# A change to a kernel

A Trainium2 kernel in raw Bass. Each change is traced through the code before it is run; then its result is given, and at the end why.

## The inputs

From the reference program:

~~~python
kernel_name = 'mk_xattn_ffn_d1_seqx_r8_4426e5'
~~~

The reference program's inputs, by name, type and shape:

~~~text
x: float32 [64, 128, 128]
ctx_1024: float32 [64, 120, 128]
mask_BxS2_bf0: bool [64, 120]
L0_xattn_Wq: float32 [128, 128]
L0_xattn_bq: float32 [128]
L0_xattn_Wk: float32 [128, 128]
L0_xattn_bk: float32 [128]
L0_xattn_Wv: float32 [128, 128]
L0_xattn_bv: float32 [128]
L0_xattn_Wo: float32 [128, 128]
L0_xattn_bo: float32 [128]
L0_ffn_Wr: float32 [8, 128]
L0_ffn_W1: float32 [8, 128, 512]
L0_ffn_b1: float32 [8, 512]
L0_ffn_W2: float32 [8, 512, 128]
L0_ffn_b2: float32 [8, 128]
~~~

## The kernel

This version passes the check below. Parts that the changes do not touch are left out, as marked.

~~~python
from contextlib import ExitStack
import concourse.bass as bass
from concourse import mybir
F32 = mybir.dt.float32
F32R = mybir.dt.float32r
U32 = mybir.dt.uint32
I32 = mybir.dt.int32
BF16 = mybir.dt.bfloat16
ALU = mybir.AluOpType
ACT = mybir.ActivationFunctionType
AX = mybir.AxisListType
P = 128
MASKED = -float(2**100)
EPS = 1e-5
class At:
    def __init__(self, pair, parity):
        self.pair, self.parity = pair, parity
# ... lines 18 to 20 left out
    def count(self, each, more=0):
        return self.pair * (2 * each) + (self.parity * each + more)
    def uses(self, each, more=0):
        return self.pair * each + (each + more)
def moe_attention(nc, x, ctx, mask, Wq, bq, Wk, bk, Wv, bv, Wo, bo, Wr, W1, b1, W2, b2, out):
    B, S, D = x.shape
    KL = ctx.shape[1]
    E, _, HID = W1.shape
# ... lines 29 to 37 stand in the diff
    NTOK = B * S
    TN = TB // P
    NT = (2 * NTOK + E * (TB - 1)) // TB
    REGION = NTOK + TB
    SPARE = E * REGION
    ROW = D + 4
    NOWHERE = 1 << 20
    NQ = B // TN
    SCALE = float(DH) ** -0.5
    N2 = 2 * S
    K2 = 2 * KL
    KW = 256
    with ExitStack() as st:
        sb = lambda name, shape, dt=F32: st.enter_context(nc.sbuf_tensor(name, shape, dt))
        sem = lambda name: st.enter_context(nc.semaphore(name))
        two = lambda name: [sem(f"{name}{k}") for k in range(2)]
        xres = sb("xres", [P, B, D])
        x2s = sb("x2s", [P, N2])
        ctxin = [sb(f"ctxin{k}", [KL, 2, D]) for k in range(2)]
        xn = [sb(f"xn{k}", [P, 2, D]) for k in range(2)]
        rows = [sb(f"rows{k}", [P, 2, 2, ROW]) for k in range(2)]
# ... lines 59 to 67 stand in the diff
        pt_all = [sb(f"pt{k}", [P, J, S]) for k in range(NP)]
        pt = [p[0:KL] for p in pt_all]
        mx = sb("mx", [P, 2, G, J])
        negm = [sb(f"negm{k}", [J * G * 2, 2, S], F32R) for k in range(2)]
        ots = [sb(f"ots{k}", [P, G, S]) for k in range(2)]
        rden = sb("rden", [P, G, J])
        on = sb("on", [P, H, DH])
# ... lines 75 to 88 stand in the diff
        ident = sb("ident", [P, P])
        wrT = sb("wrT", [P, E])
        wrraw = sb("wrraw", [E, D])
# ... lines 92 to 109 left out
        before = sb("before", [P, E], BF16)
# ... lines 111 to 135 left out
        bsb = sb("bsb", [P, E, HC + 1])
        wsp = sb("wsp", [P, 2, 2, HID], F32R)
        hid = sb("hid", [P, 2, HID])
        braw = hid[0:E * (HC + 1), 0, 0:P]
        b1tile = [sb(f"b1tile{k}", [P, HC]) for k in range(2)]
        b2tile = [sb(f"b2tile{k}", [P, 1]) for k in range(2)]
        idt = [sb(f"idt{k}", [P, TN], I32) for k in range(2)]
        idn = [sb(f"idn{k}", [P, TN], I32) for k in range(2)]
# ... lines 144 to 153 stand in the diff
        NY = 4
        wflat = flat(wsp, "p k w n").bitcast(F32).rearrange("p (k b d) -> p k b d", k=NY, b=TN)
        yin = [pt_all, [wflat[:, k] for k in range(NY)]]
        bank = [st.enter_context(nc.psum_tensor(f"bank{k}", [P, 512], F32)) for k in range(8)]
        wide = bank[0:3]
        scores = bank[3:5]
        heads = bank[5]
        small = bank[6:8]
        ysum = (bank[5], bank[7])
# ... lines 163 to 168 stand in the diff
        wr_T, prep2 = sem("wr_T"), sem("prep2")
# ... lines 170 to 177 stand in the diff
        ot_taken, ott_full, rc_done, on_done = sem("ot_taken"), sem("ott_full"), sem("rc_done"), sem("on_done")
        ont_full, ont_taken, wo_full, x1_done = sem("ont_full"), sem("ont_taken"), sem("wo_full"), sem("x1_done")
        x2t_full, x2t_taken, rl_full, rl_taken = sem("x2t_full"), sem("x2t_taken"), sem("rl_full"), sem("rl_taken")
        top_max, top_sub, top_exp, top_chain, routed = (sem(k) for k in ("top_max", "top_sub", "top_exp", "top_chain", "routed"))
        pos_full, pos_taken, pos_chain, pos_done, hot_done, kept = (
            sem(k) for k in ("pos_full", "pos_taken", "pos_chain", "pos_done", "hot_done", "kept"))
        scat, rows2, ids_done = two("scat"), sem("rows2"), sem("ids_done")
        zrow_done, spare_done, b_in = sem("zrow_done"), sem("spare_done"), sem("b_in")
        wraw_in, wsplit, wsave = sem("wraw_in"), sem("wsplit"), sem("wsave")
        cnt_full, tables, tail_done = sem("cnt_full"), sem("tables"), sem("tail_done")
        x_tile, w1_tile, w2_tile, y_out = two("x_tile"), two("w1_tile"), two("w2_tile"), two("y_out")
        xt_full, xt_hi, xt_lo, id_done, idn_done = (sem(k) for k in ("xt_full", "xt_hi", "xt_lo", "id_done", "idn_done"))
        h_full, h_hi, h_val, h_lo = sem("h_full"), sem("h_hi"), sem("h_val"), sem("h_lo")
        yt_full, yt_taken, yr_full, yr_taken = sem("yt_full"), sem("yt_taken"), sem("yr_full"), sem("yr_taken")
        y_in, fin_a, fin_b = [sem(f"y_in{k}") for k in range(4)], sem("fin_a"), sem("fin_b")
# ... lines 193 to 195 left out
        maskd = nc.dram_tensor("maskd", (B, KL), F32R, kind="Internal").ap()
        out_done = sem("out_done")
# ... lines 198 to 214 left out
        def alone(eng, semaphore, value):
            if not isinstance(value, int):
                value = eng.to_reg(value)
                eng.wait_ge(ident_done, 2)
            eng.wait_ge(semaphore, value)
# ... lines 220 to 223 left out
        def exists(s, back):
            return s is None or 0 <= s + back < NCH
        block = st.enter_context(nc.Block())
        @block.sync
        def _(sp):
            def load_x(c):
                sp.dma_start(xres[:, bass.ds(c.count(2), 2), :],
                             x[bass.ds(c.count(2), 2), :, :].rearrange("b s d -> s b d")).then_inc(x_in[c.parity], 16)
# ... lines 232 to 234 left out
            for k, b in enumerate((bq, bk)):
                sp.dma_start(brow[:, k, :], b.rearrange("(a n) -> a n", a=1).to_broadcast([2, D])).then_inc(w_in, 16)
            sp.dma_start(wrraw[:, :], Wr).then_inc(w_in, 16)
            sp.dma_start(masku[:, :], mask).then_inc(mask_in, 16)
            sp.dma_start(braw[0:E * HC, :], b1.rearrange("e (c p) -> (e c) p", p=P)).then_inc(b_in, 16)
            sp.dma_start(braw[E * HC:E * HC + E, :], b2).then_inc(b_in, 16)
            sp.dma_start(bvb[:, :], bv.rearrange("(a n) -> a n", a=1).to_broadcast([P, D])).then_inc(w_in2, 16)
            sp.dma_start(bob[:, :], bo.rearrange("(a n) -> a n", a=1).to_broadcast([P, D])).then_inc(w_in2, 16)
            def load_ctx(c):
                sp.dma_start(ctxin[c.parity][:, :, :],
                             ctx[bass.ds(c.count(2), 2), :, :].rearrange("b s d -> s b d")).then_inc(ctx_in[c.parity], 16)
# ... lines 246 to 249 left out
            sp.dma_start(maskd.bitcast(F32), maskf[:, :].bitcast(F32)).then_inc(mask_dram, 16)
            sp.wait_ge(mask_dram, 16)
            sp.wait_ge(zrow_done, 2)
            sp.dma_start(xd[SPARE:SPARE + TB, :].rearrange("(p n) w -> p n w", p=P), zrows[:, :, :]).then_inc(spare_done, 16)
            def slot(s, n):
                if n in WSLOTS:
                    e = WSLOTS[n]
                    if e >= 1:
                        sp.wait_ge(wsplit, 2 * e)
# ... lines 259 to 264 stand in the diff
                    load_x(s + 4)
# ... lines 266 to 299 stand in the diff
            slots(sp, slot)
            sp.wait_ge(tables, 1)
            for e in range(E):
                row = sp.value_load(tab_t[0:1, e:e + 1], min_val=0, max_val=SPARE - TB)
                sp.dma_start(xd[bass.ds(row, TB), :].rearrange("(p n) w -> p n w", p=P), zrows[:, :, :]).then_inc(tail_done, 16)
# ... lines 305 to 311 left out
            def step(t, n):
                ahead = range(0, 4) if n == -1 else (3,)
                for d in ahead:
                    if has(n, d - 1):
                        em = expert(t + (d - 1))
                    if has(n, d):
                        f = t + d
                        e = expert(f)
                        row = sp.value_load(tab_r[0:1, bass.ds(f.count(1), 1)], min_val=0, max_val=SPARE)
# ... lines 321 to 323 left out
                        sp.dma_start(xrow[f.parity][:, :, :],
                                     xd[bass.ds(row, TB), :].rearrange("(p n) w -> p n w", p=P)).then_inc(x_tile[f.parity], 16)
                        if third(n, d):
                            sp.wait_ge(h_full, f.count(HC, -HC))
                        sp.dma_start(wtile[f.parity][:, :, 0, :].bitcast(F32),
                                     wd.bitcast(F32)[bass.ds(e, 1)].rearrange("a p (k w n) -> (a p) k w n", k=2, w=2)[:, :, 0, :]).then_inc(w1_tile[f.parity], 16)
                    if has(n, d - 1):
# ... lines 331 to 333 left out
                        sp.dma_start(wtile[m.parity][:, :, 1, :].bitcast(F32),
                                     wd.bitcast(F32)[bass.ds(em, 1)].rearrange("a p (k w n) -> (a p) k w n", k=2, w=2)[:, :, 1, :]).then_inc(w2_tile[m.parity], 16)
                    if has(n, d):
                        if third(n, d):
                            sp.wait_ge(h_val, f.count(HC, -HC))
                        sp.dma_start(b1tile[f.parity][:, :], bsb[:, bass.ds(e, 1), 0:HC].rearrange("p a c -> p (a c)")).then_inc(w1_tile[f.parity], 16)
                    if has(n, d - 1):
                        if third(n, d - 1):
                            sp.wait_ge(yt_taken, m.count(1, -1))
                        sp.dma_start(b2tile[m.parity][:, :], bsb[:, bass.ds(em, 1), HC:HC + 1].rearrange("p a c -> p (a c)")).then_inc(w2_tile[m.parity], 16)
# ... lines 344 to 347 left out
            def load_y(k, q):
                for i in range(2):
                    sp.dma_start(yin[i][k][:, :, :],
                                 yd[bass.ds(q * TB + i * NTOK, TB), :].rearrange("(b t) d -> t b d", t=P)).then_inc(y_in[k], 16)
# ... lines 352 to 358 left out
        def _(pool):
            g = nc.gpsimd
            g.memset(ident[:, :], 0.0).then_inc(ident_done, 1)
            pool.wait_ge(ident_done, 1)
# ... lines 363 to 369 stand in the diff
            for k in range(2):
                g.memset(vs[k][:, :, :, DH:DH + 1], 1.0).then_inc(vs_zero, 1)
            g.memset(trif[:, :], 1.0).then_inc(kept, 1)
# ... lines 373 to 377 left out
            g.memset(zrows[:, :, D:D + 1].bitcast(I32), NOWHERE).then_inc(zrow_done, 1)
            for k in range(2):
                g.memset(rows[k][:, :, :, D:ROW], 0.0).then_inc(kept, 1)
            g.iota(eidx[:, :], [[1, E]], base=0, channel_multiplier=0, allow_small_or_imprecise_dtypes=True).then_inc(kept, 1)
            g.iota(region[:, :], [[REGION, E]], base=0, channel_multiplier=0, allow_small_or_imprecise_dtypes=True).then_inc(kept, 1)
            g.iota(idf[:, :], [[S, 2], [NTOK, 2]], base=0, channel_multiplier=1, allow_small_or_imprecise_dtypes=True).then_inc(kept, 1)
            g.iota(thr[:], [[0, E], [TB, NTOK // TB]], base=0, channel_multiplier=0, allow_small_or_imprecise_dtypes=True).then_inc(kept, 1)
            g.iota(tix[:], [[1, NT], [0, E]], base=0, channel_multiplier=0, allow_small_or_imprecise_dtypes=True).then_inc(kept, 1)
            pool.wait_ge(kept, 9)
            def slot(s, n):
                if exists(n, 2):
# ... lines 389 to 391 left out
                    alone(pool, lnx_done, c.count(1, 1))
                    for b in range(2):
                        xb = xres[:, bass.ds(c.count(2, b), 1), :]
                        last = g.tensor_tensor(xb, xb, bob[:, :].rearrange("p (a d) -> p a d", a=1), ALU.add)
                    last.then_inc(xbo_done, 1)
                if exists(n, 2):
# ... lines 398 to 404 stand in the diff
                if n in WSLOTS:
                    e = WSLOTS[n]
                    pool.wait_ge(wraw_in, 32 * (e + 1))
                    if e >= 1:
                        pool.wait_ge(wsave, 16 * e)
                    g.tensor_scalar(wsp[:, 0], hid[:], 1.0, 0.0, ALU.mult, ALU.add).then_inc(wsplit, 1)
                    pool.wait_ge(wsplit, 2 * e + 1)
                    g.tensor_tensor(wsp[:, 1], hid[:], wsp[:, 0], ALU.subtract).then_inc(wsplit, 1)
                if exists(n, -1):
# ... lines 414 to 416 left out
                    g.tensor_scalar(rw[:, :, 1, 0:D], rw[:, :, 0, 0:D], 1.0, 0.0, ALU.mult, ALU.add).then_inc(rows2, 1)
                    g.tensor_scalar(rw[:, :, :, D:D + 1].bitcast(I32).rearrange("p b k a -> p (b k a)"), idf[:, :], 1.0, 0.0, ALU.mult, ALU.add).then_inc(rows2, 1)
                    alone(pool, rows2, r.count(3, 2))
                    g.tensor_scalar(idf[:, :], idf[:, :], 1.0, float(N2), ALU.mult, ALU.add).then_inc(rows2, 1)
# ... lines 421 to 429 left out
            def keep_places(t, n, d):
# ... lines 431 to 435 left out
                g.tensor_copy(idt[f.parity][:, :], xrow[f.parity][:, :, D:D + 1].bitcast(I32).rearrange("p n a -> p (n a)")).then_inc(id_done, 1)
# ... lines 437 to 457 left out
        def _(dve):
            v = nc.vector
            chain = [0]
            def link(ins):
                chain[0] += 1
                ins.then_inc(dve_chain, 1)
                dve.wait_ge(dve_chain, chain[0])
            def put(ins):
                chain[0] += 1
                ins.then_inc(dve_chain, 1)
            def settle():
                dve.wait_ge(dve_chain, chain[0])
            def normalise(m, first):
                s, k = m
                src = small[0][:, :].rearrange("p (h r) -> p h r", h=H)
# ... lines 473 to 475 left out
                v.reciprocal(rden[:].rearrange("p g j -> p (g j)"), src[:, :, DH]).then_inc(rc_done, 1)
# ... lines 477 to 479 left out
                v.tensor_tensor(on[:], src[:, :, 0:DH],
                                rden[:].rearrange("p g (j a) -> p (g j) a", a=1).to_broadcast([P, H, DH]),
                                ALU.mult).then_inc(on_done, 1)
            def residual(m):
# ... lines 484 to 486 left out
                xb = xres[:, bass.ds(s.count(2, k), 1), :].rearrange("p a d -> p (a d)")
                v.tensor_tensor(xb, small[1][:, 0:D], xb, ALU.add).then_inc(x1_done, 1)
            def slot(s, n):
# ... lines 490 to 492 left out
                def lower_qk():
                    if not exists(n, 2):
# ... lines 495 to 507 stand in the diff
                        return
                    dve.wait_ge(ln_chain, (s + 3).count(LN, 3 + k))
                    if k == 0:
                        v.tensor_scalar(nve[:, :], ve[:, :], -0.5, None, ALU.mult)
                        last = v.tensor_scalar(vbits[:, :], ve[:, :].bitcast(I32), 1, None, ALU.logical_shift_right)
                    elif k == 1:
                        last = v.tensor_scalar(ys[0][:, :].bitcast(I32), vbits[:, :], -1.0, float(0x5F3759DF), ALU.mult, ALU.add)
                    elif k % 3 == 2:
                        last = v.tensor_tensor(yy[:, :], ys[(k - 2) // 3 % 2][:, :], ys[(k - 2) // 3 % 2][:, :], ALU.mult)
# ... lines 517 to 523 left out
                def route(k):
# ... lines 525 to 529 left out
                    elif k == 1:
                        dve.wait_ge(top_exp, r.count(1, 1))
                        v.tensor_reduce(tsum[:, :], tope[:], op=ALU.add, axis=AX.X).then_inc(top_chain, 1)
# ... lines 533 to 542 left out
                    elif k == 4:
                        dve.wait_ge(top_chain, r.count(6, 4))
                        v.tensor_tensor(rows[r.parity][:, :, :, D + 1], tope[:, :, 0:2],
                                        tinv[:].rearrange("p (b a) -> p b a", a=1).to_broadcast([P, 2, 2]),
                                        ALU.mult).then_inc(routed, 1)
# ... lines 548 to 585 left out
                def norm_x1():
                    if exists(n, -1):
# ... lines 588 to 591 left out
                        if exists(n, -3):
                            dve.wait_ge(scat[m.parity], m.uses(64, -64))
# ... lines 594 to 607 left out
                if exists(n, 3):
                    f = s + 3
                    dve.wait_ge(x_in[f.parity], f.uses(16))
# ... lines 611 to 623 left out
                if todo:
                    alone(dve, ln_chain, (s + 3).count(LN, 1))
                    for b, src in todo:
                        last = v.bn_aggr(mv[:, b, :], stats[:, b, :])
                    last.then_inc(ln_chain, 1)
                if todo:
                    dve.wait_ge(ln_chain, (s + 3).count(LN, 2))
                    v.tensor_scalar(ve[:, :], mv[:, :, 1], EPS, None, ALU.add).then_inc(ln_chain, 1)
                newton(0)
                newton(1)
                newton(2)
# ... lines 635 to 641 stand in the diff
                    if u < 4:
                        newton(2 * u + 3)
                    if u in (0, 7):
# ... lines 645 to 653 left out
                if exists(n, 1):
                    dve.wait_ge(nm_full, c.count(1, 1))
                    nsrc = small[0][0:J * G * 2, 0:S]
                    v.tensor_scalar(negm[k][:, 0, :], nsrc, -1.0, None, ALU.mult).then_inc(nm_split, 1)
                    dve.wait_ge(nm_split, c.count(2, 1))
                    v.scalar_tensor_tensor(negm[k][:, 1, :], nsrc, -1.0, negm[k][:, 0, :], ALU.mult, ALU.subtract).then_inc(nm_split, 1)
                if exists(n, -1):
# ... lines 661 to 671 left out
                    v.tensor_tensor(topd[:], top[:], top[:, :, 0:1].to_broadcast([P, 2, E]), ALU.subtract).then_inc(top_sub, 1)
# ... lines 673 to 675 left out
            put(v.memset(mv[:], 1.0))
            for k in range(2):
                put(v.memset(xcT[k][:, N2 + K2:N2 + KW], 0.0))
            link(v.memset(stats[:], 1.0))
            dve.wait_ge(ident_done, 2)
# ... lines 681 to 700 stand in the diff
            dve.wait_ge(w_in2, 32)
            dve.wait_ge(bo_done, 3)
            v.tensor_tensor(bob[:, :], bank[4][:, 0:D], bob[:, :], ALU.add).then_inc(bo_done, 1)
# ... lines 704 to 710 stand in the diff
            dve.wait_ge(wr_T, 2)
            put(v.tensor_copy(bsb[:, :, 0:HC], small[0][:, E:E + E * HC].rearrange("p (e c) -> p e c", e=E)))
            put(v.tensor_copy(bsb[:, :, HC:HC + 1], small[0][:, E + E * HC:2 * E + E * HC].rearrange("p (e a) -> p e a", a=1)))
            v.tensor_copy(wrT[:, :], small[0][:, 0:E]).then_inc(prep, 1)
            dve.wait_ge(kept, 9)
            put(v.tensor_copy(tri[:, :], trif[:, :]))
            put(v.memset(ones[:, :], 1.0))
            link(v.memset(before[:, :], 0.0))
# ... lines 719 to 736 left out
            v.tensor_tensor(tab_t[:, :], cnt[:, :], region[0:1, :], ALU.add).then_inc(tables, 1)
            def lower(t, c):
                dve.wait_ge(h_val, t.count(HC, c + 1))
                v.tensor_tensor(hhl[:, 1, c, :], hid[:, c % 2, :], hhl[:, 0, c, :], ALU.subtract).then_inc(h_lo, 1)
            def lower_x(t):
                dve.wait_ge(xt_hi, t.count(1, 1))
                v.tensor_tensor(xTl[t.parity], bank[4][:, :], xTh[t.parity], ALU.subtract).then_inc(xt_lo, 1)
            def step(t, n):
                if n == -1:
                    lower_x(t + 1)
                for c in range(HC):
# ... lines 748 to 751 left out
                    if c == 2 and has(n, -1):
                        p = t + -1
                        dve.wait_ge(yr_full, p.count(1, 1))
                        if third(n, -1):
                            dve.wait_ge(y_out[p.parity], p.uses(64, -64))
                        dve.wait_ge(idn_done, p.count(1, 1))
                        v.tensor_tensor(yrow[p.parity][:], bank[6][:, :].rearrange("p (n d) -> p n d", n=TN),
                                        shn[p.parity][:].rearrange("p (n a) -> p n a", a=1).to_broadcast([P, TN, D]), ALU.mult).then_inc(yr_taken, 1)
                if has(n, 0):
# ... lines 761 to 763 left out
                    v.tensor_scalar(yT[:, :], ysum[t.parity][:, :], b2tile[t.parity][:, 0:1], None, ALU.add).then_inc(yt_taken, 1)
            tiles(dve, step)
            def combine(k, it):
                q = it * NY + k
                dve.wait_ge(y_in[k], it * 32 + 32)
                for i, done in enumerate((fin_a, fin_b)):
# ... lines 770 to 772 left out
                    v.tensor_tensor(xb, yin[i][k][:, :, :], xb, ALU.add).then_inc(done, 1)
# ... lines 774 to 777 left out
        def _(act):
            a = nc.scalar
            act.wait_ge(w_in, 7 * 16)
            for raw, halves in ((1, wk2), (0, wq2)):
# ... lines 782 to 793 stand in the diff
                    if t >= NP or n != 0:
                        act.wait_ge(pv_done, s.count(8, t - NP + 1))
                    a.activation(pt[t % NP][:].rearrange("p j q -> p (j q)"), scores[t % 2][0:KL, :], ACT.Exp,
# ... lines 797 to 802 stand in the diff
                    if t < 7:
# ... lines 804 to 813 stand in the diff
                        act.wait_ge(v_full, c.count(1, 1))
                        if n is None or n >= 1:
                            act.wait_ge(pv_done, s.count(8))
                        a.activation(vs[c.parity][:, :, :, 0:DH].rearrange("p b h d -> p (b h) d"),
                                     small[0][0:KL, 0:2 * D].rearrange("p (b h d) -> p (b h) d", b=2, h=H), ACT.Copy).then_inc(v_taken, 1)
                    if t == 2 and exists(n, 2):
                        f = s + 2
                        act.wait_ge(tx_full, f.count(1, 1))
                        if n is None or n >= 0:
                            act.wait_ge(hl_done, s.count(1, 1))
                            act.wait_ge(v_full, s.count(1, 1))
                        a.activation(xcT[f.parity][:, 0:N2 + K2], small[1][:, 0:N2 + K2], ACT.Copy).then_inc(tx_taken, 1)
                    if t == 6 and exists(n, 0):
                        take_on(s, 0)
                    if t == 6 and exists(n, -1):
# ... lines 829 to 831 left out
                        a.activation(x2s[:, :], small[0][:, 0:N2], ACT.Copy).then_inc(x2t_taken, 1)
# ... lines 833 to 837 left out
            def take_heads(s, b, n):
# ... lines 839 to 841 left out
                a.activation(ots[b][:].rearrange("p g q -> p (g q)"), heads[:, :], ACT.Copy).then_inc(ot_taken, 1)
            def take_on(s, k):
# ... lines 844 to 848 left out
                a.activation(onT[:, :], small[1][:, 0:S], ACT.Copy).then_inc(ont_taken, 1)
            slots(act, slot)
            def upper_x(t, n, d):
                f = t + d
                act.wait_ge(xt_full, f.count(1, 1))
                if third(n, d):
                    act.wait_ge(h_full, f.count(HC, -HC))
                a.activation(xTh[f.parity], bank[4][:, :], ACT.Copy).then_inc(xt_hi, 1)
            def step(t, n):
# ... lines 858 to 860 left out
                for c in range(HC):
                    if has(n, 1):
                        if c == 0:
                            act.wait_ge(w1_tile[f.parity], f.uses(32))
                        bias = b1tile[f.parity][:, c:c + 1]
                        act.wait_ge(h_full, f.count(HC, c + 1))
                        a.activation(hhl[:, 0, c, :], bank[c][:, :], ACT.Gelu, bias=bias).then_inc(h_hi, 1)
                        if c >= 2 or n != -1:
                            act.wait_ge(h_lo, f.count(HC, c - 1))
                        a.activation(hid[:, c % 2, :], bank[c][:, :], ACT.Gelu, bias=bias).then_inc(h_val, 1)
# ... lines 871 to 873 left out
            with act.Fori(0, NQ) as q:
                act.wait_ge(fin_b, q + 1)
                act.dma_start(out[bass.ds(q * TN, TN), :, :].rearrange("b s d -> s b d"),
                              xres[:, bass.ds(q * TN, TN), :]).then_inc(out_done, 16)
            act.wait_ge(out_done, 16 * NQ)
        @block.tensor
        def _(pe):
            t_ = nc.tensor
            pe.wait_ge(ident_done, 2)
            pe.wait_ge(w_in, 7 * 16)
            pe.wait_ge(b_in, 32)
            t_.transpose(small[0][:, 0:E], wrraw[:, :], ident[0:E, 0:E]).then_inc(wr_T, 1)
            nb = E * (HC + 1)
            t_.transpose(small[0][:, E:E + nb], braw[:, :], ident[0:nb, 0:nb]).then_inc(wr_T, 1)
            pe.wait_ge(w_in2, 32)
# ... lines 889 to 921 stand in the diff
                elif n != -1:
                    pe.wait_ge(on_done, (c + -1).count(2))
                for b in range(2):
                    last = t_.matmul(small[0][0:KL, b * D:(b + 1) * D],
                                     xcT[c.parity][:, N2 + b * KL:N2 + (b + 1) * KL], wraw[:, 2, :], start=True, stop=True)
                last.then_inc(v_full, 1)
            def turn_heads(s, k):
                pe.wait_ge(ot_taken, s.count(2, k + 1))
                for g in range(G):
                    last = t_.transpose(small[0][:, g * P:(g + 1) * P], ots[k % 2][:, g, :], ident[:, :])
                last.then_inc(ott_full, 1)
            def turn_on(s, k):
                pe.wait_ge(on_done, s.count(2, k + 1))
                t_.transpose(small[1][:, 0:S], on[:].rearrange("p h d -> p (h d)"), ident[:, :]).then_inc(ont_full, 1)
# ... lines 936 to 958 stand in the diff
                if g == 0 and not (n == 0 and b == 0):
                    pe.wait_ge(ot_taken, s.count(2, b))
                for j in range(J):
                    last = t_.matmul(heads[R * j:R * j + R, g * S:(g + 1) * S], vs[s.parity][:, b, G * g + j, :],
                                     pt[t % NP][:, j, :], start=True, stop=True, tile_position=(0, R * j))
# ... lines 964 to 975 stand in the diff
                    turn_on(s, -1)
                if exists(n, 0):
                    by_key(s, 0, n)
                    by_key(s, 1, n)
                if exists(n, -1):
                    project_out(s, -1)
                for t in range(8):
                    if exists(n, 0):
# ... lines 984 to 991 stand in the diff
                        pe.wait_ge(ctx_in[f.parity], f.uses(16))
                        if exists(n, -1):
                            pe.wait_ge(x1_done, s.count(2, 0))
                        elif n != -2:
                            pe.wait_ge(tx_taken, n + 2)
                        for b in range(2):
                            t_.transpose(small[1][:, b * S:(b + 1) * S], xn[f.parity][:, b, :], ident[:, :])
# ... lines 999 to 1008 stand in the diff
                            pe.wait_ge(tx_taken, s.count(1, 3))
                        else:
                            pe.wait_ge(x1_done, s.count(2, 0) if exists(n, -1) else 2 * NCH)
# ... lines 1012 to 1014 left out
                        for b in range(2):
                            dst = small[1][:, 16 + b * E:16 + (b + 1) * E]
                            t_.matmul(dst, tri[:, :], taken[:, b, :], start=True, stop=False)
# ... lines 1018 to 1041 left out
                    if exists(n, 1) and t == 7:
                        pe.wait_ge(w_free, c.count(8, 8))
# ... lines 1044 to 1049 left out
                        t_.transpose(small[0][0:J * G * 2, 0:S], mx[:].rearrange("p b g j -> p (b g j)"), ident[:, :]).then_inc(nm_full, 1)
# ... lines 1051 to 1132 left out
~~~

## The check

Each version is built for the chip and then run in the instruction-level simulator with its race detector on. The run must end, and the outputs must be finite and agree with the reference within bounds. A version can fail by a data race, a semaphore race, a deadlock, NaN or inf, wrong values, a read of memory that it has not written, or a refusal by the build. The simulator fills memory that was never written with NaN and refuses most reads of bytes that still belong to an earlier tile. The race detector takes semaphore waits and drains, with what follows from them, as order. Queue order serves between TensorE's matmuls and transposes, except in the row-tile case below; on another engine it does not order a compute instruction's write after an earlier compute instruction's read, whatever the distance. It also counts as data races, when nothing orders them, two engines on one PSUM bank and 32-partition quadrant, reads included; two matmuls from different row tiles of one tiling mode into one bank and quadrant; and two Pool instructions in which different Q7 cores both read or both write the same 16 partitions, the cores being counted from each operand's start partition. A wait on an engine's compute instruction covers its earlier compute instructions. Most reads of SBUF or PSUM bytes last written under another tensor's name are refused, padding included.

## Change 1, to the kernel above

~~~diff
--- before.py
+++ after.py
@@ -29,9 +29,8 @@
     H, DH = 16, 8
     G, J = 4, 4
     R = 32
-    MSK, MHI, MLO = 31, 3, 7
-    KIND = 4
-    UNITS, PROJ = 9, 5
+    MHI, MLO, MSK = 24, 25, 26
+    BQ = (1, 2, 0, 1, 2, 0, 1, 0)
     NCH = B // 2
     HC = HID // P
     TB = 512
@@ -59,9 +58,11 @@
         xcT = [sb(f"xcT{k}", [P, N2 + KW]) for k in range(2)]
         xcTh = [sb(f"xcTh{k}", [P, N2 + KW], F32R) for k in range(2)]
         xcTl = [sb(f"xcTl{k}", [P, N2 + KW], F32R) for k in range(2)]
-        comp = sb("comp", [P, 4, KW], F32R)
-        dense = [sb(f"dense{k}", [P, G, 2, KW], F32R) for k in range(2)]
-        blk = [sb(f"blk{k}", [P, G, J, 2, KW], F32R) for k in range(2)]
+        comp = [sb(f"comp{k}", [P, N2 + KW], F32R) for k in ("hi", "lo")]
+        qs = [sb(f"qs{k}", [P, 2, G, S], F32R) for k in range(2)]
+        ks = [sb(f"ks{k}", [P, G, K2], F32R) for k in range(2)]
+        qb = [sb(f"qb{k}", [P, 2, G, J, S], F32R) for k in range(2)]
+        kb = [sb(f"kb{k}", [P, G, J, K2], F32R) for k in range(2)]
         vs_all = [sb(f"vs{k}", [P, 2, H, R]) for k in range(2)]
         vs = [v[0:KL] for v in vs_all]
         NP = 4
@@ -75,14 +76,18 @@
         onT = sb("onT", [P, S])
         wq2 = [sb(f"wq{k}", [P, D], F32R) for k in ("hi", "lo")]
         wk2 = [sb(f"wk{k}", [P, D], F32R) for k in ("hi", "lo")]
+        selq = [sb(f"selq{k}", [P, G, J, R], F32R) for k in ("hi", "lo")]
+        selk = [sb(f"selk{k}", [P, G, J, R], F32R) for k in ("hi", "lo")]
         wraw = sb("wraw", [P, 4, D])
         brow = sb("brow", [2, 2, D])
         augw = sb("augw", [2, D], F32R)
-        aug = [sb(f"aug{k}", [P, D], F32R) for k in "qk"]
+        bias = [sb(f"bias{k}", [P, D], F32R) for k in "qk"]
+        augk = sb("augk", [P, J, R], F32R)
+        augx = [sb(f"augx{k}", [P, KW], F32R) for k in range(2)]
         ones2 = sb("ones2", [P, N2], F32R)
         masku = sb("masku", [B, KL], mask.dtype)
         maskf = sb("maskf", [B, KL], F32R)
-        rowsel = [sb(f"rowsel{k}", [P, 1]) for k in "qk"]
+        qcol = sb("qcol", [P, 1])
         bvb = sb("bvb", [P, D])
         bvT = sb("bvT", [P, P])
         bob = sb("bob", [P, D])
@@ -144,10 +149,10 @@
         sht = [sb(f"sht{k}", [P, TN]) for k in range(2)]
         shn = [sb(f"shn{k}", [P, TN]) for k in range(2)]
         flat = lambda t, spec: t[:].rearrange(f"{spec} -> p ({spec[2:]})")
-        kflat = [blk[k][:].rearrange("p g j w n -> p (g j w n)") for k in range(2)]
+        kflat = [flat(kb[k], "p g j n") for k in range(2)]
         wtile = [kflat[k][:, 0:4 * HID].rearrange("p (k w n) -> p k w n", k=2, w=2) for k in range(2)]
         xTh, xTl = ([kflat[k][:, 4 * HID + i * TB:4 * HID + (i + 1) * TB] for k in range(2)] for i in range(2))
-        hhl = kflat[0][:, 4 * HID + 2 * TB:4 * HID + 2 * TB + 2 * HC * TB].rearrange("p (k c t) -> p k c t", k=2, c=HC)
+        hhl = flat(qb[0], "p b g j q").rearrange("p (k c t) -> p k c t", k=2, c=HC)
         xrow = [rows[k][:].rearrange("p a b w -> p (a b) w") for k in range(2)]
         yT = flat(ots[0], "p g q")
         yrow = [vs_all[0][:, k].rearrange("p h r -> p (h r)").rearrange("p (n d) -> p n d", n=TN) for k in range(2)]
@@ -163,6 +168,7 @@
         w_in, w_in2 = sem("w_in"), sem("w_in2")
         x_in, ctx_in = two("x_in"), two("ctx_in")
         mask_in, mask_f, mask_dram = sem("mask_in"), sem("mask_f"), sem("mask_dram")
+        mask_row = two("mask_row")
         ident_done, pool_done, bo_done = sem("ident_done"), sem("pool_done"), sem("bo_done")
         wst_hi, vs_zero = sem("wst_hi"), sem("vs_zero")
         prep = sem("prep")
@@ -170,8 +176,9 @@
         lnx_done, ln2_done, ln_chain, dve_chain = sem("lnx_done"), sem("ln2_done"), sem("ln_chain"), sem("dve_chain")
         tx_full, tx_taken, hi_done, hl_done, xbo_done = (sem(k) for k in ("tx_full", "tx_taken", "hi_done", "hl_done", "xbo_done"))
         w_full, w_free = sem("w_full"), sem("w_free")
-        comp_hi, comp_lo, drow_set = sem("comp_hi"), sem("comp_lo"), sem("drow_set")
-        drow, blks, mrow = two("drow"), two("blks"), two("mrow")
+        comp_full, comp_hi, comp_lo = sem("comp_full"), sem("comp_hi"), sem("comp_lo")
+        unit_full, unit_free = sem("unit_full"), sem("unit_free")
+        qblk, kblk, mrow = two("qblk"), two("kblk"), two("mrow")
         v_full, v_taken = sem("v_full"), sem("v_taken")
         mx_done, nm_full, nm_split = sem("mx_done"), sem("nm_full"), sem("nm_split")
         b_full, exp_done, pv_done = sem("b_full"), sem("exp_done"), sem("pv_done")
@@ -259,6 +266,14 @@
                     sp.dma_start(hid[:, 0, :], W1[e]).then_inc(wraw_in, 16)
                     sp.dma_start(hid[:, 1, :].rearrange("p (c n) -> p c n", c=HC),
                                  W2[e].rearrange("(c p) n -> p c n", p=P)).then_inc(wraw_in, 16)
+                if exists(n, 2):
+                    c = s + 2
+                    if n is None or n >= 0:
+                        sp.wait_ge(unit_full, s.count(4, 2))
+                    if n is not None and n < 0:
+                        sp.wait_ge(prep, 1)
+                    sp.dma_start(augx[c.parity][2:3, 0:K2].bitcast(F32).rearrange("a (b k) -> a b k", b=2),
+                                 maskd.bitcast(F32)[bass.ds(c.count(2), 2), :].rearrange("(a b) k -> a b k", a=1)).then_inc(mask_row[c.parity], 16)
                 if exists(n, 4):
                     if exists(n, 2):
                         sp.wait_ge(lnx_done, s.count(1, 3))
@@ -266,34 +281,23 @@
                 if exists(n, 3) and (n is None or n >= -1):
                     sp.wait_ge(tx_full, s.count(1, 2))
                     load_ctx(s + 3)
-                if exists(n, 2):
-                    c = s + 2
-                    k = c.parity
-                    if n is None or n >= 0:
-                        sp.wait_ge(b_full, s.count(8, 8))
-                    else:
-                        sp.wait_ge(drow_set, 4)
-                    sp.dma_start(dense[k][MSK:P:R, :, 1, 0:K2].bitcast(F32),
-                                 maskd.bitcast(F32)[bass.ds(c.count(2), 2), :].rearrange("(a c b) k -> a c (b k)", a=1, c=1)
-                                 .to_broadcast([J, G, K2])).then_inc(drow[k], 16)
-                    sp.wait_ge(comp_lo, c.count(1, 1))
-                    for part, src in enumerate((comp[:, 1:4:2, :], comp[:, 1:3, :], comp[:, 0:4:3, :])):
-                        for g in range(G):
-                            sp.dma_start(dense[k][part:P:KIND, g].bitcast(F32),
-                                         src[R * g:R * g + R].bitcast(F32)).then_inc(drow[k], 16)
-                    sp.wait_ge(drow[k], c.uses(16 * (1 + 3 * G)))
-                    if n is not None and n < 0:
-                        sp.wait_ge(pool_done, 2)
-                    for j in range(J):
-                        sp.dma_start(blk[k][R * j:R * j + R, :, j].bitcast(F32).rearrange("p g w n -> p g (w n)"),
-                                     dense[k][R * j:R * j + R].bitcast(F32).rearrange("p g w n -> p g (w n)")).then_inc(blks[k], 16)
                 if exists(n, 1):
                     c = s + 1
+                    for ready, dense, blocks, done in ((2, ks, kb, kblk), (4, qs, qb, qblk)):
+                        sp.wait_ge(unit_free, c.count(4, ready))
+                        if n is not None and n < 1:
+                            sp.wait_ge(pool_done, 4)
+                        for j in range(J):
+                            src, dst = (x[c.parity][R * j:R * j + R] for x in (dense, blocks))
+                            if blocks is qb:
+                                src, dst = src.rearrange("p b g q -> p (b g) q"), dst.rearrange("p b g j q -> p (b g) j q")
+                            sp.dma_start(dst[:, :, j, :].bitcast(F32), src.bitcast(F32)).then_inc(done[c.parity], 16)
                     sp.wait_ge(nm_split, c.count(2, 2))
-                    for half, row in enumerate((MHI, MLO)):
-                        for b in range(2):
-                            sp.dma_start(blk[c.parity][row:row + 1, :, :, 0, b * S:(b + 1) * S].bitcast(F32).rearrange("a g j q -> a (g j) q"),
-                                         negm[c.parity][b * G * J:(b + 1) * G * J, half, :].bitcast(F32)).then_inc(mrow[c.parity], 16)
+                    sp.wait_ge(qblk[c.parity], c.uses(64))
+                    for half in range(2):
+                        row = MHI + half
+                        sp.dma_start(qb[c.parity][row:row + 1].rearrange("a b g j q -> a (b g j) q").bitcast(F32),
+                                     negm[c.parity][:, half, :].bitcast(F32)).then_inc(mrow[c.parity], 16)
                 if n in WSLOTS:
                     sp.wait_ge(wsplit, 2 * (WSLOTS[n] + 1))
                     sp.dma_start(wd[WSLOTS[n]].bitcast(F32), wsp[:].rearrange("p k w n -> p (k w n)").bitcast(F32)).then_inc(wsave, 16)
@@ -363,7 +367,8 @@
             g.affine_select(out=ident[:, :], in_=ident[:, :], compare_op=ALU.not_equal, fill=1.0, base=0,
                             pattern=[[-1, P]], channel_multiplier=1).then_inc(ident_done, 1)
             for k in range(2):
-                g.memset(blk[k][:].bitcast(F32), 0.0).then_inc(pool_done, 1)
+                g.memset(kb[k][:, :, :, :].bitcast(F32), 0.0).then_inc(pool_done, 1)
+                g.memset(qb[k][:].bitcast(F32), 0.0).then_inc(pool_done, 1)
             for k in range(2):
                 g.memset(vs[k][:], 0.0).then_inc(vs_zero, 1)
             pool.wait_ge(vs_zero, 2)
@@ -398,7 +403,7 @@
                     k = c.parity
                     pool.wait_ge(tx_taken, c.count(1, 1))
                     if n is None or n >= 0:
-                        alone(pool, w_full, s.count(UNITS, 1))
+                        alone(pool, comp_full, s.count(1, 1))
                     g.tensor_scalar(xcTh[k][:, :], xcT[k][:, :], 1.0, 0.0, ALU.mult, ALU.add).then_inc(hi_done, 1)
                     alone(pool, hi_done, c.count(1, 1))
                     g.tensor_tensor(xcTl[k][:, :], xcT[k][:, :], xcTh[k][:, :], ALU.subtract).then_inc(hl_done, 1)
@@ -495,13 +500,13 @@
                         return
                     f = s + 2
                     dve.wait_ge(comp_hi, f.count(1, 1))
-                    v.tensor_tensor(comp[:, 0:4:2, :], wide[PROJ % 3][:, :].rearrange("p (w n) -> p w n", w=2),
-                                    comp[:, 1:4:2, :], ALU.subtract).then_inc(comp_lo, 1)
+                    if n != -2:
+                        dve.wait_ge(unit_full, c.count(4, 4))
+                    v.tensor_tensor(comp[1][:, :], wide[2][:, :], comp[0][:, :], ALU.subtract).then_inc(comp_lo, 1)
                 def best(u):
                     b, gg = divmod(u, G)
-                    i = u + (u >= PROJ)
-                    dve.wait_ge(w_full, c.count(UNITS, u + 2 + (u >= PROJ and exists(n, 2))))
-                    v.tensor_reduce(mx[:, b, gg, :], wide[i % 3][:, 0:J * KL].rearrange("p (j k) -> p j k", j=J),
+                    dve.wait_ge(w_full, c.count(8, u + 1))
+                    v.tensor_reduce(mx[:, b, gg, :], wide[BQ[u]][:, 0:J * KL].rearrange("p (j k) -> p j k", j=J),
                                     op=ALU.max, axis=AX.X).then_inc(w_free, 1)
                 def newton(k):
                     if not todo:
@@ -635,7 +640,7 @@
                 if exists(n, 1) and (n is None or n >= 0):
                     dve.wait_ge(nm_full, c.count(1))
                 for u in range(8):
-                    if u == PROJ:
+                    if u == 7:
                         lower_qk()
                     if exists(n, 1):
                         best(u)
@@ -681,20 +686,20 @@
             slot(At(-2, 1), -3)
             dve.wait_ge(mask_in, 16)
             v.tensor_copy(maskf[:, :], masku[:, :]).then_inc(mask_f, 1)
-            put(v.memset(ones2[:].bitcast(F32), 0.0))
-            for k in range(2):
-                put(v.memset(aug[k][:].bitcast(F32), 0.0))
+            for t in (ones2, *bias, augk, *selq, *selk, augx[0], augx[1]):
+                put(v.memset(t[:].bitcast(F32), 0.0))
+            dve.wait_ge(ident_done, 2)
+            put(v.tensor_reduce(qcol[:, :], ident[:, MSK:P:R], op=ALU.add, axis=AX.X))
             settle()
             put(v.memset(ones2[0:2, :].bitcast(F32), 1.0))
             for k in range(2):
-                put(v.memset(dense[k][:].bitcast(F32), 1.0))
-            dve.wait_ge(ident_done, 2)
-            put(v.tensor_reduce(rowsel[0][:, :], ident[:, MSK:P:R], op=ALU.add, axis=AX.X))
-            put(v.tensor_reduce(rowsel[1][:, :], ident[:, KIND - 1:P:KIND], op=ALU.add, axis=AX.X))
-            settle()
-            for k in range(2):
-                v.tensor_scalar(dense[k][:, :, 0], dense[k][:, :, 0].bitcast(F32), rowsel[0][:, 0:1], MASKED, ALU.mult, ALU.mult).then_inc(drow_set, 1)
-                v.tensor_scalar(dense[k][:, :, 1], dense[k][:, :, 1].bitcast(F32), rowsel[1][:, 0:1], None, ALU.mult).then_inc(drow_set, 1)
+                put(v.memset(augx[k][0:3, :].bitcast(F32), 1.0))
+            wide_rows = ident[:, :].rearrange("p (g j d) -> p g j d", g=G, j=J)
+            for select, kinds in zip((*selq, *selk), ((0, 1), (2,), (0, 2), (1,))):
+                for kind in kinds:
+                    put(v.tensor_copy(select[:, :, :, DH * kind:DH * kind + DH], wide_rows))
+            put(v.tensor_copy(augk[0:3, :, MHI:MLO + 1], ident[0:3, 0:1].rearrange("p (j r) -> p j r", j=1).to_broadcast([3, J, 2])))
+            put(v.tensor_scalar(augk[0:3, :, MSK:MSK + 1], ident[0:3, 2:3].rearrange("p (j r) -> p j r", j=1).to_broadcast([3, J, 1]), MASKED, None, ALU.mult))
             dve.wait_ge(w_in, 7 * 16)
             dve.wait_ge(bo_done, 1)
             v.tensor_copy(bvT[:, :], bank[3][:, 0:P]).then_inc(bo_done, 1)
@@ -704,7 +709,7 @@
             settle()
             for k in range(2):
                 link(v.tensor_scalar(augw[:, :], brow[:, k, :], ident[0:2, 1:2], None, ALU.mult))
-                link(v.tensor_tensor(aug[k][0:2, :], brow[:, k, :], augw[:, :], ALU.subtract))
+                link(v.tensor_tensor(bias[k][0:2, :], brow[:, k, :], augw[:, :], ALU.subtract))
             for k, (raw, halves) in enumerate(((1, wk2), (0, wq2))):
                 dve.wait_ge(wst_hi, k + 1)
                 put(v.tensor_tensor(halves[1][:, :], wraw[:, raw, :], halves[0][:, :], ALU.subtract))
@@ -782,12 +787,19 @@
                 a.activation(halves[0][:, :], wraw[:, raw, :], ACT.Copy).then_inc(wst_hi, 1)
             def upper_qk(s, n):
                 f = s + 2
-                if n == -2:
-                    act.wait_ge(w_full, 1)
+                act.wait_ge(comp_full, f.count(1, 1))
+                if n != -2:
+                    act.wait_ge(unit_full, (s + 1).count(4, 4))
+                a.activation(comp[0][:, :], wide[2][:, :], ACT.Copy).then_inc(comp_hi, 1)
+            def rows_out(c, u, n):
+                act.wait_ge(unit_full, c.count(4, u + 1))
+                gs = slice(2 * (u % 2), 2 * (u % 2) + 2)
+                src = wide[u % 3][:, :].rearrange("p (g n) -> p g n", g=2)
+                if u < 2:
+                    a.activation(ks[c.parity][:, gs, :], src[:, :, 0:K2], ACT.Copy).then_inc(unit_free, 1)
                 else:
-                    act.wait_ge(w_full, (s + 1).count(UNITS, PROJ + 2))
-                    act.wait_ge(drow[1 - f.parity], (s + 1).uses(16 * (1 + 3 * G)))
-                a.activation(comp[:, 1:4:2, :], wide[PROJ % 3][:, :].rearrange("p (w n) -> p w n", w=2), ACT.Copy).then_inc(comp_hi, 1)
+                    a.activation(qs[c.parity][:, :, gs, :], src.rearrange("p g (b q) -> p b g q", b=2), ACT.Identity,
+                                 bias=qcol[:, 0:1]).then_inc(unit_free, 1)
             def exponentials(s, t, n):
                 if exists(n, 0):
                     act.wait_ge(b_full, s.count(8, t + 1))
@@ -797,6 +809,9 @@
                                  scale=SCALE).then_inc(exp_done, 1)
             def slot(s, n):
                 c = s + 1
+                if exists(n, 1):
+                    rows_out(c, 0, n)
+                    rows_out(c, 1, n)
                 if exists(n, -1):
                     take_on(s, -1)
                 for t in range(8):
@@ -804,10 +819,12 @@
                         exponentials(s, t, n)
                     if t == 6:
                         exponentials(s, 7, n)
+                    if t in (1, 2) and exists(n, 1):
+                        rows_out(c, t + 1, n)
+                    if t == 5 and exists(n, 2):
+                        upper_qk(s, n)
                     if t == 4 and exists(n, 0):
                         take_heads(s, 0, n)
-                    if t == 4 and exists(n, 2):
-                        upper_qk(s, n)
                     if t == 2 and exists(n, 1):
                         if n == -1:
                             act.wait_ge(vs_zero, 4)
@@ -889,33 +906,39 @@
             t_.transpose(bank[3][:, 0:P], bvb[:, :], ident[:, :]).then_inc(bo_done, 1)
             pe.wait_ge(bo_done, 2)
             t_.matmul(bank[4][:, 0:D], bvT[:, :], wraw[:, 3, :], start=True, stop=True).then_inc(bo_done, 1)
-            def unit_free(s, i, n):
-                if i >= 3:
-                    if i - 3 != PROJ:
-                        pe.wait_ge(w_free, (s + 1).count(2 * G, i - 2 - (i - 3 > PROJ)))
-                    elif exists(n, 2):
-                        pe.wait_ge(comp_lo, s.count(1, 3))
-                    else:
-                        pe.wait_ge(w_free, (s + 1).count(2 * G, i - 5))
-                elif n != -1:
-                    pe.wait_ge(w_free, s.count(2 * G, i + 6))
-                elif i == PROJ % 3:
-                    pe.wait_ge(comp_lo, 1)
             def project(s, n):
                 f = s + 2
                 k = f.parity
                 if n == -2:
                     pe.wait_ge(prep, 1)
                 else:
-                    unit_free(s, PROJ, n)
+                    pe.wait_ge(w_free, (s + 1).count(8, 5))
                 pe.wait_ge(hl_done, f.count(1, 1))
-                for (hi, lo), cols, bias in ((wq2, slice(0, N2), aug[0]), (wk2, slice(N2, N2 + KW), aug[1])):
-                    dst = wide[PROJ % 3][:, cols]
+                for (hi, lo), cols, add in ((wq2, slice(0, N2), bias[0]), (wk2, slice(N2, N2 + KW), bias[1])):
+                    dst = wide[2][:, cols]
                     t_.matmul(dst, hi[:, :], xcTh[k][:, cols], start=True, stop=False)
                     t_.matmul(dst, hi[:, :], xcTl[k][:, cols], start=False, stop=False)
                     t_.matmul(dst, lo[:, :], xcTh[k][:, cols], start=False, stop=False)
-                    last = t_.matmul(dst, bias[:, :], ones2[:, :], start=False, stop=True)
-                last.then_inc(w_full, 1)
+                    last = t_.matmul(dst, add[:, :], ones2[:, :], start=False, stop=True)
+                last.then_inc(comp_full, 1)
+            def spread(c, u, n):
+                if u == 0:
+                    pe.wait_ge(comp_lo, c.count(1, 1))
+                    pe.wait_ge(mask_row[c.parity], c.uses(16))
+                    if n != -1:
+                        pe.wait_ge(w_free, c.count(8))
+                if u == 3:
+                    pe.wait_ge(unit_free, c.count(4, 1))
+                halves, cols = ((selk, slice(N2, N2 + KW)), (selq, slice(0, N2)))[u // 2]
+                for gg in range(2):
+                    g = 2 * (u % 2) + gg
+                    dst = wide[u % 3][:, gg * KW:(gg + 1) * KW]
+                    hi, lo = (w[:, g].rearrange("p j r -> p (j r)") for w in halves)
+                    t_.matmul(dst, hi, comp[0][:, cols], start=True, stop=False)
+                    last = t_.matmul(dst, lo, comp[1][:, cols], start=False, stop=u >= 2)
+                    if u < 2:
+                        last = t_.matmul(dst, augk[:].rearrange("p j r -> p (j r)"), augx[c.parity][:, :], start=False, stop=True)
+                last.then_inc(unit_full, 1)
             def values(c, n):
                 if n == 0:
                     pe.wait_ge(nm_split, 2)
@@ -936,23 +959,24 @@
             def project_out(s, k):
                 pe.wait_ge(ont_taken, s.count(2, k + 1))
                 t_.matmul(small[1][:, 0:D], onT[:, :], wraw[:, 3, :], start=True, stop=True).then_inc(wo_full, 1)
-            def by_query(s, u, n):
-                c = s + 1
+            def by_query(c, u, n):
                 b, g = divmod(u, G)
-                i = u + (u >= PROJ)
                 if u == 0:
-                    pe.wait_ge(blks[c.parity], c.uses(64))
-                unit_free(s, i, n)
-                t_.matmul(wide[i % 3][:, 0:J * KL].rearrange("p (j k) -> p j k", j=J), dense[c.parity][:, g, 0, b * S:(b + 1) * S],
-                          blk[c.parity][:, g, :, 1, b * KL:(b + 1) * KL], start=True, stop=True).then_inc(w_full, 1)
+                    pe.wait_ge(kblk[c.parity], c.uses(64))
+                if u < 3:
+                    pe.wait_ge(unit_free, c.count(4, max(u + 2, 3)))
+                else:
+                    pe.wait_ge(w_free, c.count(8, u - (2 if u < 7 else 1)))
+                t_.matmul(wide[BQ[u]][:, 0:J * KL].rearrange("p (j k) -> p j k", j=J), qs[c.parity][:, b, g, :],
+                          kb[c.parity][:, g, :, b * KL:(b + 1) * KL], start=True, stop=True).then_inc(w_full, 1)
             def by_key(s, t, n):
                 b, g = divmod(t, G)
                 if t == 0:
-                    pe.wait_ge(mrow[s.parity], s.uses(64))
+                    pe.wait_ge(mrow[s.parity], s.uses(32))
                 if n != 0 or t >= 2:
                     pe.wait_ge(exp_done, s.count(8, t - 1))
-                t_.matmul(scores[t % 2][0:KL, :].rearrange("p (j q) -> p j q", j=J), dense[s.parity][:, g, 1, b * KL:(b + 1) * KL],
-                          blk[s.parity][:, g, :, 0, b * S:(b + 1) * S], start=True, stop=True).then_inc(b_full, 1)
+                t_.matmul(scores[t % 2][0:KL, :].rearrange("p (j q) -> p j q", j=J), ks[s.parity][:, g, b * KL:(b + 1) * KL],
+                          qb[s.parity][:, b, g, :, :], start=True, stop=True).then_inc(b_full, 1)
             def weigh(s, t, n):
                 b, g = divmod(t, G)
                 pe.wait_ge(exp_done, s.count(8, t + 1))
@@ -964,12 +988,16 @@
                 last.then_inc(pv_done, 1)
             def slot(s, n):
                 c = s + 1
+                if exists(n, 1):
+                    spread(c, 0, n)
                 if exists(n, -1):
                     if n == NCH:
                         pe.wait_ge(x2t_taken, NCH - 1)
                     else:
                         pe.wait_ge(nm_split, s.count(2, 2))
                     turn_heads(s, -1)
+                if exists(n, 1):
+                    spread(c, 1, n)
                 if exists(n, -1):
                     if exists(n, -2):
                         pe.wait_ge(rl_taken, s.count(1, -1))
@@ -984,8 +1012,10 @@
                         weigh(s, t, n)
                         if t < 6:
                             by_key(s, t + 2, n)
-                    if exists(n, 1) and t == 1:
-                        values(c, n)
+                    if exists(n, 1) and t in (0, 1):
+                        spread(c, t + 2, n)
+                        if t == 1:
+                            values(c, n)
                     if exists(n, 2) and t == 1:
                         f = s + 2
                         pe.wait_ge(lnx_done, f.count(1, 1))
@@ -999,10 +1029,10 @@
                         for b in range(2):
                             last = t_.transpose(small[1][:, N2 + b * KL:N2 + (b + 1) * KL], ctxin[f.parity][:, b, :], ident[0:KL, 0:KL])
                         last.then_inc(tx_full, 1)
-                    if exists(n, 1) and t >= 2:
-                        for u in ((0, 1), (2, 3), (4,), (5, 6), (7,), ())[t - 2]:
-                            by_query(s, u, n)
-                    if exists(n, 2) and t == 4:
+                    if exists(n, 1) and 2 <= t < 7:
+                        for u in ((0, 1), (2, 3), (4, 5), (6,), (7,))[t - 2]:
+                            by_query(c, u, n)
+                    if exists(n, 2) and t == 5:
                         project(s, n)
                     if exists(n, -2) and t == 2:
                         if exists(n, 2):
~~~

### Trace

1. Hunks in order.
 - Constants: MHI, MLO, MSK = 24, 25, 26; BQ maps eight key-max units to wide banks; KIND, UNITS, PROJ go.
 - SBUF: `comp` becomes hi/lo [P, 512]; `dense`/`blk` become `qs`, `ks`, `qb`, `kb`; `selq`, `selk`, `bias`, `augk`, `augx`, `qcol` are new.
 - Aliases: `kflat` on `kb`, `hhl` on `qb[0]`.
 - Semaphores: `mask_row`, `comp_full`, `unit_full`, `unit_free`, `qblk`, `kblk` come; `drow`, `blks`, `drow_set` go.
 - SP: mask row DMA, block scatters, negm rows. Pool: memsets, one wait. DVE: `lower_qk`, `best`, set-up. ACT: `upper_qk`, `rows_out`. PE: `project`, `spread`, `by_query`, `by_key`, slot order.

2. Shapes. S = 128 and N2 = 256 follow from `xres` [P, B, D] and the 128-wide transposes; D = H*DH = 128. `augx` is [P, 256] and K2 <= KW. `dst` in `spread` is 256 columns; `comp[0][:, cols]` gives 256 both for `slice(0, N2)` and `slice(N2, N2+KW)`. Stationary `w[:, g]` flattens j r to 4*32 = 128. `src` in `rows_out` is [P, 2, 256]; `ks[:, gs, :]` is [P, 2, K2]. `qs[c.parity][:, :, gs, :]` is [P, 2b, 2g, S] against "p b g q": equal.

3. Space per partition, new: comp 2*2048 = 4096; qs 2*4096 = 8192; ks 2*4*K2*4 = 32*K2; qb 2*2*4*4*128*4 = 32768; kb 2*16*K2*4 = 128*K2; sel 4*2048 = 8192; augk 512; augx 2048; bias 1024 (as aug); qcol 4. Old: comp 4096, dense 2*8192 = 16384, blk 2*4*4*2*256*4 = 65536, rowsel 8. With K2 at most 256, new kb is at most 32768 and ks 8192. New total is at most about 96.8 KB against about 86.0 KB old: growth up to 10.7 KB. Other allocations are unprinted, so the total cannot be formed.

4. Does `kflat` hold its tails? It needs 4*HID + 2*TB = 4*HID + 1024 elements; kb holds 16*K2 per partition. `hhl` needs 2*HC*512 elements; qb[0] holds 4096, so the rearrange "p (k c t)" with k=2, c=HC gives t = 512 exactly for HC = 4, HID = 512. `wflat` agrees: wsp has 4*HID = 2048 elements as 4*(4*128) = 2048. Then kflat needs 2048+1024 = 3072, so K2 >= 192, KL >= 96. braw has E*(HC+1) rows at most 128. KL is `ctx.shape[1]`, 120 by the printed inputs, so K2 = 240 and kb holds 3840. `KW = 256` and the memset `xcT[k][:, N2 + K2:N2 + KW]` agree with K2 < 256. If KL were 77 (a text context), 16*154 = 2464 < 3072 and the slices would fall short. The old tile used j w n with KW, 8192 elements. What bounds KL? `best` has `wide[..., 0:J*KL]`, KL <= 128. The author moved `hhl` to qb because kb shrank, which fits a kb of 3072 or more: K2 = 192, KL = 96 gives exactly 3072. The slice size is a build matter, and 3840 is above 3072; no fault is shown.

5. Set-up order on DVE. Memset of the zeros, `qcol` from `ident[:, 26:P:32]`, then `settle()`. `augx[k][0:3]` is set to 1.0, sel columns are copied from `wide_rows`: `ident` as p g j d, with D = 128 = 4*4*8, sel[:, g, j, 8*kind + d] = ident[p, g*32+j*8+d]. Destination [P, G, J, 8] matches. `augk[0:3, :, 24:26]` takes `ident[0:3, 0:1]`: partition 0 gets 1, rows 1 and 2 get 0. `augk[0:3, :, 26]` takes ident column 2: partition 2 times MASKED. All start at partition 0. Are the writes into the f32r tiles rounded? The tile dtype is F32R and the copies write it as such; values 1, 0, -2^100 are exact. The prior code also memset via `.bitcast(F32)`. Since 2^100*mask 0/1, products are exact.

6. When do PE and SP see these? `spread` for c=0 in slot n=-1 waits `comp_lo`, a DVE instruction after set-up? `slot(At(-2,1), -3)` on DVE precedes set-up; n=-2 `lower_qk` comes after in the `slots` loop, so `comp_lo` >= 1 covers set-up. ACT's `rows_out` reads `qcol` after `unit_full`, which follows `comp_lo`: ordered by consequence. SP's mask row DMA at n<0 waits `prep` 1, and the `prep` increment on `v.tensor_copy(wrT...)` comes later than the augx memsets: covered.

7. Mask row. n=-2: c = 0, parity 0; n=-1: c = 1, parity 1; n=0: c=2, wait `unit_full >= s.count(4, 2)` with s=0: 2, the units u=0,1 of chunk 0 that read `augx[0]`. Correct. The DMA source needs `mask_dram`, awaited earlier on SP. `mask_row[parity]`.uses(16) is one DMA per chunk per parity: pair*16+16. The exact count holds; the next increment on that semaphore (chunk c+2) waits on `unit_full` past `spread(c,1)`, which follows the PE wait. Is `n is None` steady state with exists true: covered.

8. Spread's banks. u=0 -> wide[0], 1 -> wide[1], 2 -> wide[2], 3 -> wide[0]. Previous users: `by_query` units in BQ (1,2,0,1,2,0,1,0), and project in wide[2]. u=0 waits `w_free >= c.count(8)`, all eight bests of the previous chunk; that covers banks 0 and 1. u=2 uses wide[2], last holder project, with readers `upper_qk` (comp_hi) and `lower_qk` (comp_lo): u=0 waits `comp_lo`. DVE waited `comp_hi`, so ACT is covered. u=3 on wide[0] waits `unit_free` 1 (rows_out 0 read). Good.

9. `by_query`: u=0 bank 1, waits kblk and `unit_free >= 3`: max(2,3)=3, rows 0..2. It needs rows_out 1 on wide[1] and qs half 0 (unit 2). u=1 bank 2: 3. u=2 bank 0: `unit_free` 4 (rows_out 3). g = 2 needs qs groups 2,3 from unit 3: covered. u=3 bank 1 needs best(0): w_free 1 = 3-2. u=4 bank 2 needs best(1): 2. u=5 bank 0, best(2): 3. u=6 bank 1, best(3): 4. u=7 bank 0, best(5): 7-1 = 6. Right. project in wide[2] needs best(4): `w_free >= (s+1).count(8,5)`. Right.

10. Slot order for deadlock. PE at t=2..6 issues by_query (0,1),(2,3),(4,5),(6),(7); project at t=5 after by_query 6. by_query 7 waits best(5). DVE calls `lower_qk` before best(7), after best(6). `lower_qk` needs `comp_hi`, hence project, hence best(4). No cycle. ACT: upper_qk at t=5 after exponentials(5); needs project, which at PE t=5 follows weigh(5) and by_key(7); by_key 7 waits exp_done 6 = exponentials(5), before upper_qk. Good. ACT's exponentials(7) comes at t==6.
 rows_out(2) and (3) on ACT at t=1,2; PE spread 2, 3 at t=0,1. PE t=0: weigh(0) waits exp 1; by_key(2) waits exp_done 1; spread(2) has no further wait. ACT t=1: exponentials(1) then rows_out(2). spread(3) waits unit_free 1, taken at slot start. PE at t=1 then `values`, ACT at t=2 copies v. Fine.

11. Reuse of `ks`/`qs`/`kb`/`qb`. ACT `rows_out(c,0)` overwrites `ks[parity]` last read by by_key of chunk c-2 and the kblk DMA of c-2. In slot s with c = s+1, chunk s-1's by_key ran in the previous slot; `exponentials(s-1, 7)` on ACT waited b_full for it, earlier on ACT. The DMA reads from ks: PE's by_query waited kblk 64, `unit_full` of chunk c follows on PE. qs[c-2] read by by_query, PE earlier; and qblk DMA: SP waited it before mrow, and by_key waited mrow. Good.
 SP's kb[c-parity] write after by_query(c-2): `unit_free` of c follows `unit_full`, issued on PE after by_query(c-2), whose completion best saw via w_full. qb write after by_key(c-2): ordered through exp_done and ACT's `unit_free`. Good.

12. mrow. `negm[k]` is [32 partitions, 2, S]; source `negm[:, half, :]` is 32 x 128; mx column order is b g j, so destination "a (b g j) q" matches. mrow count 2*16 = 32 per use, agreeing with `s.uses(32)`. Does the j-block scatter collide at row 24? SP waits qblk 64 before mrow: the scatter for j=0 puts qs rows 0..31 in first, rows 24 and 25 are then overwritten. For j=1..3 rows 24, 25 of block columns j must also hold negm, and they do: row 24 for all b g j. But ks rows 24+32j all have 1 through augk in all J (row 0 times ones), so contraction row 24 in ks is 1 and adds negm for every j. Rows 56, 88, 120 of qs hold 0 plus qcol, and qcol at p sums ident[p, 26::32], i.e. 1 at p=26,58,90,122. So qs row 24 is 0, row 26 is 1, giving mask. In by_query, kb rows 24, 25 times qs zero: 0. Good.

13. Does the split add up? qs kinds: selq hi in 0, 1 and lo in 2; selk hi in 0, 2 and lo in 1: hi*hi, hi*lo, lo*hi. Right. Rows 27..31 are zero. wide columns hold K2..KW bits unread. `comp` pad: xcT pad is zeroed, so finite.

14. Engine legality: ACT Identity with `bias=qcol[:, 0:1]`, F32, fine; Identity against Copy and Exp needs no value check, being in every set by the Trainium skill's account of filler functions. Output 4-D `qs[:, :, gs, :]` [P,2,2,128] is within three free dims. DMA `dst[:, :, j, :]` for qb: [32, 8, 128]; for kb [32, 4, K2]. mrow destination: [1, 32, 128] against source [32, 128]: the destination has one extra dim "a", the rearranged shape is (1, 32, 128) and the source (32, 128). The removed line likewise had `a (g j) q` against a 2-D [16, S] source on the same builder call, in a version that built; element counts are equal.

15. `pool.wait alone(comp_full, s.count(1,1))` guards xcTh[k] of chunk s+2 against project of chunk s: comp_full s+1. Right. ACT's comp[0] overwrite waits `unit_full` (s+1) 4: all spread readers done; for n=-2 nothing earlier. DVE comp[1] likewise. Pool memsets four, SP waits `pool_done` 4 at n<1.

16. PSUM cross-engine: wide[2] between spread 2, rows_out 2, by_query 1: unit_free 3. wide[0]'s first by_query u=2 waits 4. project in chunk n=-2: fresh bank. At n = -1, spread u=0 waits comp_lo, bank 2 free. The last chunk: project absent, spread 2 of final chunk waits comp_lo of itself. `w_free` at n=-1 skipped; count(8) of c=0 is 0.

17. Tail aliases: `hhl` on qb[0] is written by ACT after the slots; by_key's last reads are covered by exponentials on ACT. `wtile` on kb: SP DMA after `tables`, which follows best in DVE order. The tail's `hhl` no longer shares kb[0]. Weighing: no fault is found in the printed lines. The riskiest access is `spread(c, 2)` overwriting wide[2] with no wait of its own, closed by `pe.wait_ge(comp_lo, c.count(1, 1))` in unit 0. What stays open is SBUF growth. The forecast is a pass.

Verdict before the run: it passes the check (chance of passing: 77 in 100).

### Result

The version passed the check. It also gave the right result on a Trainium2 chip.

## Why change 1 passed

A near version failed with a data race:

~~~text
RaceCondition: Single-core race (core 0)
READ(qs0) without proper synchronization with prior op WRITE(qs0) which is Activation instruction #7, but this READ is only synchronized with Activation instructions through #6.
Prior Instruction I-3881 : ACT Activation wait:S[unit_full]>=3 out=[dt.float32r@qs0_set:[[1024, 128], [512, 2], [1, 256]]] in=[dt.float32@bank2_set:[[512, 128], [128, 2], [256, 2], [1, 128]], dt.float32@qcol_set:[[1, 128], [1, 1]], 1, 0] func=ActivationFunctionType.Identity  update:S[unit_free]++1
[cut]
~~~

From that version to this one:

~~~diff
--- before.py
+++ after.py
@@ -965,5 +965,5 @@
                     pe.wait_ge(kblk[c.parity], c.uses(64))
                 if u < 3:
-                    pe.wait_ge(unit_free, c.count(4, u + 2))
+                    pe.wait_ge(unit_free, c.count(4, max(u + 2, 3)))
                 else:
                     pe.wait_ge(w_free, c.count(8, u - (2 if u < 7 else 1)))
~~~

`by_query` for u=0 was the easiest place to break. It reads `qs[c.parity][:, b, g, :]` with b=0, g=0 as the stationary operand. `rows_out(c, 2, n)` writes those groups, and that is the third `unit_free` increment of a chunk. The other waits of u=0 do not reach that write: `kblk` covers only the `kb` DMAs, which SP issues after `unit_free` 2.

The near version waited `c.count(4, u + 2)`. For u=0 that is 2, which covers the two `ks` copies and the bank `wide[1]`, but not `qs`. Its message says this: the READ of `qs0` is synchronized with Activation instructions through #6, while the WRITE is #7. That write is I-3881, which waits `unit_full` >= 3 and takes `bank2` and `qcol`, so it is unit 2 of chunk 0. The message does not name the reader; it is likely `by_query` u=0.

Chunk 0 fits the code. In later slots `weigh(s, 2, n)` first waits for `exponentials` 2, which ACT issues after `rows_out` 2. At n=-1 there is no `weigh`.

`max(u + 2, 3)` raises only u=0, to 3; u=1 and u=2 keep 3 and 4. The rule comes from the race detector and the message: a cross-engine read needs a wait that reaches the writing instruction.

The trace in hindsight. The forecast was right. Step 9 decided it: for u=0 it computed `max(2,3)=3` and gave the reason, "qs half 0 (unit 2)", which is the write named in the near version's message. Step 17 picked `spread(c, 2)` on `wide[2]` as the riskiest access; the run shows that the `qs` read of u=0 was the one that had failed.



The result settles the doubt left open in step 3: the tiles fit. That step rested on left-out allocations. It also settles the operand and DMA shapes in step 14.

To carry over. When a matmul takes an operand straight from a tile that another engine fills in several counted pieces, check for each unit that the awaited count reaches the piece it reads, not just the bank it reuses, and check the first trip, where waits from neighbouring work are absent.
